# A change to a kernel

A Trainium2 kernel in raw Bass. Each change is traced through the code before it is run; then its result is given, and at the end why.

## The inputs

From the reference program:

~~~python
kernel_name = 'mk_perceiver_d1_seqx_r4_68ec63'
~~~

The reference program's inputs, by name, type and shape:

~~~text
x: float32 [32, 32, 256]
ctx_1024: float32 [32, 257, 256]
mask_Bx1x1xS2_if1: int32 [32, 1, 1, 257]
L0_xattn_Wq: float32 [256, 256]
L0_xattn_bq: float32 [256]
L0_xattn_Wk: float32 [256, 256]
L0_xattn_bk: float32 [256]
L0_xattn_Wv: float32 [256, 256]
L0_xattn_bv: float32 [256]
L0_xattn_Wo: float32 [256, 256]
L0_xattn_bo: float32 [256]
L0_attn_Wq: float32 [256, 256]
L0_attn_Wk: float32 [256, 256]
L0_attn_Wv: float32 [256, 256]
L0_attn_Wo: float32 [256, 256]
L0_attn_bo: float32 [256]
L0_ffn_gate_w: float32 [256, 8]
L0_ffn_w1: float32 [8, 256, 1024]
L0_ffn_w2: float32 [8, 1024, 256]
~~~

## The kernel

This version passes the check below. Parts that the changes do not touch are left out, as marked.

~~~python
from contextlib import ExitStack
import concourse.bass as bass
from concourse import mybir
import numpy as np
ALU = mybir.AluOpType
ACT = mybir.ActivationFunctionType
F32 = mybir.dt.float32
BF16 = mybir.dt.bfloat16
I32 = mybir.dt.int32
X = mybir.AxisListType.X
B, S, D = 32, 32, 256
KEYS = 257
H, DK = 16, 16
E, CAP, HID = 8, 8, 1024
# ... lines 15 to 17 left out
TILES = B // BT
# ... lines 19 to 24 left out
HC = HID // P
NEG = -10000.0
CONSTS = [("ident", P), ("headmask", 8), ("diag", P), ("expand", HG * DK), ("rep", S), ("cos", DK), ("sin", DK),
# ... lines 28 to 34 left out
def tables():
# ... lines 36 to 41 left out
    a["expand"] = (p[:, None] // S == np.arange(HG * DK)[None] // DK)
# ... lines 43 to 45 left out
    a["cos"] = np.repeat(np.cos(ang), 2, axis=1)
    sign = np.where(np.arange(DK) % 2 == 0, -1.0, 1.0)
    a["sin"] = np.repeat(np.sin(ang), 2, axis=1) * sign
# ... lines 49 to 56 left out
    def __init__(self, sem, steps, base=0):
        self.sem, self.n, self.base = sem, len(steps), base
        self.at = {s: k + 1 for k, s in enumerate(steps)}
    def done(self, t, step):
        return t * self.n + (self.base + self.at[step])
# ... lines 62 to 65 left out
def perceiver(nc, a, out):
    ctx = ExitStack()
    with ctx:
# ... lines 69 to 82 left out
        gate = sb("gate", [P, C, E])
# ... lines 84 to 93 left out
        x_all = sb("x_all", [P, TILES, D])
# ... lines 95 to 110 left out
        hT = blocks[:].rearrange("p i (j n) -> p i j n", j=HC)
# ... lines 112 to 122 left out
        x1 = sb("x1", [P, D])
# ... lines 124 to 128 left out
        x2 = sb("x2", [P, D])
        hold = sb("hold", [P, 1])
        xn = sb("xn", [P, D])
# ... lines 132 to 147 left out
        gmx = sb("gmx", [P, 1])
        gex = sb("gex", [P, E])
        gsm = sb("gsm", [P, 1])
        gri = sb("gri", [P, 1])
        gp = sb("gp", [P, E])
        dsp = sb("dsp", [P, E, S])
        cgt = sb("cgt", [P, E, S])
        cge = sb("cge", [P, E, S])
        rank = sb("rank", [P, E])
        sel = sb("sel", [P, E, BT * CAP])
        selw = sb("selw", [P, E, BT * CAP])
        xin = sb("xin", [P, C, E, TILES * BT * CAP])
        selT = sb("selT", [P, TILES, 2, P])
        w1s = [sb(f"w1s{i}", [P, C, HID]) for i in range(2)]
        w2s = [sb(f"w2s{i}", [P, HC, D]) for i in range(2)]
# ... lines 163 to 166 left out
        mbk = [bank(f"mbk{i}") for i in range(2)]
        s_const, s_w, s_x, s_mask = (sem(n) for n in ("s_const", "s_w", "s_x", "s_mask"))
        s_ctx, s_mrow, s_mst = sem("s_ctx"), sem("s_mrow"), sem("s_mst")
        s_w1, s_w2 = ([sem(f"s_w{j}_{i}") for i in range(2)] for j in (1, 2))
# ... lines 171 to 173 left out
        pro_xn = sig("pro_xn", ["xn"])
        pro_xT = sig("pro_xT", ["xT"])
# ... lines 176 to 198 left out
        dve_a = sig("dve_a", ["last", "plus", "norm", "att", "x1"])
        dve_s = sig("dve_s", ["stats", "aggr", "xn", "xT", "cos", "sin0", "sin1", "rope", "scaled", "max", "sub",
                              "sum", "rinv", "probs", "turned", "mask0", "mask1", "sum0", "sum1", "x2", "kept"])
        pool_s = sig("pool_s", ["x1b", "var", "rstd", "kblk0", "kblk1"])
        act_s = sig("act_s", ["v0", "v1", "v2", "v3", "qk", "exp"])
        pe_x = sig("pe_x", ["xT", "qk", "v", "qkT", "scores", "pv", "projected"])
        dve_g = sig("dve_g", ["stats", "aggr", "xn", "xT", "max", "rinv", "p", "spread", "gt", "ge", "gt_m",
                              "ge_m", "both", "rank", "sel", "selw", "xin0", "xin1", "selT"])
        pool_g = sig("pool_g", ["var", "rstd"])
        act_g = sig("act_g", ["exp"])
        pe_g = sig("pe_g", ["xT", "logits", "others", "xin0", "xin1", "selT"])
        EQ = 4
        pe_h = sig("pe_h", [f"h{e}{j}" for e in range(EQ) for j in range(HC // 2)])
        act_h = sig("act_h", [f"h{e}{j}" for e in range(EQ) for j in range(HC // 2)])
# ... lines 213 to 225 left out
        def ring_read(t, s, n):
            u = place[(id(s), n)]
            last, step = uses[u - 2]
            return (last.sem, last.done(t, step)) if u >= 2 else (last.sem, last.whole(t))
# ... lines 230 to 242 left out
        def _(sp):
            sp.dma_start(cst[:], a["consts"]).then_inc(s_const, 16)
            sp.dma_start(mask_i[:], a["mask"]).then_inc(s_mask, 16)
            sp.dma_start(x_all[:], a["x"].rearrange("(t p) d -> p t d", p=P)).then_inc(s_x, 16)
            for dst, n in ((wq, "wq"), (wk, "wk"), (wv, "wv"), (wo, "wo"), (wqkv, "wqkv"), (wo2, "wo2"), (gate, "gate")):
                sp.dma_start(dst[:], a[n].rearrange("(c p) n -> p c n", p=P)).then_inc(s_w, 16)
            sp.dma_start(ctx_last[:], a["ctx_last"].rearrange("(c p) n -> p c n", p=P)).then_inc(s_w, 16)
            sp.dma_start(cols[:], a["cols"].rearrange("p (j c) -> p j c", c=C)).then_inc(s_w, 16)
            for j in range(2):
                sp.dma_start(bo_b[:, j, :], a["bo"][j].partition_broadcast(P)).then_inc(s_w, 16)
            ctx_d = a["ctxT"].rearrange("t (c p) n -> t p c n", p=P)
            def load_tile(t):
                if later(t):
                    sp.wait_ge(pe_v.sem, pe_v.whole(t))
                src = ctx_d[t] if isinstance(t, int) else ctx_d[bass.ds(t, 1)].rearrange("t p c n -> (t p) c n")
                sp.dma_start(ctxT, src).then_inc(s_ctx, 16)
                if later(t):
                    sp.wait_ge(pe_s.sem, pe_s.whole(t))
                sp.dma_start(mrow[0:1, :], terms[bass.ds(t, 1), :]).then_inc(s_mrow, 16)
# ... lines 262 to 269 stand in the diff
            sp.dma_start(a["mask_terms"], mask_b[:]).then_inc(s_mst, 16)
            sp.wait_ge(s_mst, 16)
            sp.wait_ge(pro.sem, pro.done(0, "mrow0"))
            load_tile(0)
            load_expert(0)
            load_expert(1)
            with sp.Fori(1, TILES) as t:
                load_tile(t)
            for e in range(2, E):
                load_expert(e)
            for t in range(TILES):
                sp.wait_ge(dve_f.sem, dve_f.done(t, "f"))
                sp.dma_start(out[t * P:(t + 1) * P, :], fin[:, t % 2, :]).then_inc(s_out[t % 2], 16)
            for i in range(2):
                sp.wait_ge(s_out[i], 16 * TILES // 2)
        @block.tensor
        def _(pe):
# ... lines 287 to 295 left out
            for t in range(TILES):
                pe.wait_ge(pro_xn.sem, pro_xn.done(t, "xn"))
                if t >= 2:
                    pe.wait_ge(pro_xT.sem, pro_xT.done(t - 2, "xT"))
                for c in range(C):
                    m = pe.transpose(mbk[t % 2][:, c * P:(c + 1) * P], xn1[:, t % 2, c * P:(c + 1) * P], ident)
                m.then_inc(pro_t.sem, 1)
                if t % 4 == 3:
                    n = t // 4
                    pe.wait_ge(pro_xT.sem, pro_xT.done(t, "xT"))
# ... lines 306 to 314 left out
            pe.wait_ge(pro_xT.sem, pro_xT.done(TILES - 1, "xT"))
            pe.wait_ge(pro.sem, pro.done(0, "row1"))
            def keys(t, i):
                if later(t) or i >= 2:
                    pe.wait_ge(*ring_read(t, act_k, f"k{i}"))
                c, (o, n) = i // 3, PIECES[i % 3]
                for j in range(C):
                    m = mm(ring_bank(act_k, f"k{i}")[:, 0:n], wk[:, j, c * P:(c + 1) * P], ctxT[:, j, o:o + n],
                           start=(j == 0), stop=(j == C - 1))
                m.then_inc(pe_k.sem, 1)
# ... lines 325 to 353 left out
            def attend(t, p):
                b, c = p // 2, p % 2
                if p == 0:
                    if later(t):
                        pe.wait_ge(dve_a.sem, dve_a.whole(t))
                if p == 4:
                    pe.wait_ge(dve_o.sem, dve_o.done(t, "mask0"))
                pe.wait_ge(turned[p % 2].sem, turned[p % 2].done(t, f"t{p}"))
                pe.wait_ge(dve_v.sem, dve_v.done(t, f"v{b}"))
                for gg in range(2):
                    g = 2 * c + gg
                    for kt in range(KT):
                        m = mm(obk[64 * gg:64 * gg + 64, c * 256 + (b % 2) * P:c * 256 + (b % 2 + 1) * P],
# ... lines 367 to 373 stand in the diff
                for k, r in enumerate((rep_r, rep_p)):
                    for g in range(G):
                        o = k * 256 + (g // 2) * P
# ... lines 377 to 382 stand in the diff
                m.then_inc(pe_e.sem, 1)
            def self_xT(u):
                pe.wait_ge(dve_s.sem, dve_s.done(u, "xn"))
                for c in range(C):
                    m = pe.transpose(mbk[1][:, c * P:(c + 1) * P], xn[:, c * P:(c + 1) * P], ident)
                m.then_inc(pe_x.sem, 1)
            def self_qkv(u):
                pe.wait_ge(dve_s.sem, dve_s.done(u, "xT"))
                for o, n, bk in ((0, 512, mbk[0]), (512, D, mbk[1])):
                    for j in range(C):
                        m = mm(bk[:, 0:n], xT2[:, j, :], wqkv[:, j, o:o + n], start=(j == 0), stop=(j == C - 1))
                    m.then_inc(pe_x.sem, 1)
            def self_qkT(u):
                pe.wait_ge(dve_s.sem, dve_s.done(u, "rope"))
                for j in range(4):
                    m = pe.transpose(mbk[0][:, j * P:(j + 1) * P], rot_a[:, j * P:(j + 1) * P], ident)
                m.then_inc(pe_x.sem, 1)
            def self_scores(u):
                pe.wait_ge(act_s.sem, act_s.done(u, "qk"))
                pe.wait_ge(pool_s.sem, pool_s.done(u, "kblk1"))
                for b in range(BT):
                    for c in range(C):
                        m = mm(mbk[0][S * b:S * b + S, c * 256:(c + 1) * 256], qk2[:, 0, c, S * b:S * b + S],
                               kblk[:, c, b, :], start=True, stop=True)
                m.then_inc(pe_x.sem, 1)
            def self_attend(u):
                pe.wait_ge(dve_s.sem, dve_s.done(u, "turned"))
                pe.wait_ge(act_s.sem, act_s.done(u, "v3"))
                for g in range(G):
                    for b in range(BT):
                        m = mm(mbk[g // 2][64 * (g % 2):64 * (g % 2) + 64, b * P:(b + 1) * P],
                               vz[:, b, g * 64:(g + 1) * 64], pT2[:, g * P:(g + 1) * P], start=True, stop=True)
                m.then_inc(pe_x.sem, 1)
            def self_project(u):
                pe.wait_ge(dve_s.sem, dve_s.done(u, "sum1"))
                for j in range(C):
                    m = mm(mbk[0][:, 0:D], att2[:, j, :], wo2[:, j, :], start=(j == 0), stop=(j == C - 1))
                m.then_inc(pe_x.sem, 1)
            def route_xT(w):
                pe.wait_ge(dve_g.sem, dve_g.done(w, "xn"))
                for c in range(C):
                    m = pe.transpose(mbk[0][:, c * P:(c + 1) * P], xn3[:, c * P:(c + 1) * P], ident)
                m.then_inc(pe_g.sem, 1)
            def route_logits(u, w):
                if u is not None:
                    pe.wait_ge(act_s.sem, act_s.done(u, "v3"))
                pe.wait_ge(dve_g.sem, dve_g.done(w, "xT"))
                for j in range(C):
                    m = mm(mbk[1][:, 0:E], xT3[:, j, :], gate[:, j, :], start=(j == 0), stop=(j == C - 1))
                m.then_inc(pe_g.sem, 1)
            def route_others(w):
                pe.wait_ge(dve_g.sem, dve_g.done(w, "spread"))
                mm(mbk[1][:, 0:E * S], k_("batch_ones"), dsp[:].rearrange("p e s -> p (e s)"),
                   start=True, stop=True).then_inc(pe_g.sem, 1)
            def route_gather(u, w):
                pe.wait_ge(dve_g.sem, dve_g.done(w, "selw"))
                for c in range(C):
                    mm(mbk[1][:, c * 256:(c + 1) * 256], xn3[:, c * P:(c + 1) * P],
                       sel[:].rearrange("p e s -> p (e s)"), start=True, stop=True).then_inc(pe_g.sem, 1)
                if u is not None:
                    pe.wait_ge(dve_s.sem, dve_s.done(u, "scaled"))
                flat = selw[:].rearrange("p e s -> p (e s)")
                for k in range(2):
# ... lines 446 to 497 stand in the diff
            def hidden(r, k, e):
                for j in range(HC // 2):
                    if k:
                        pe.wait_ge(act_h.sem, act_h.done(r, f"h{k - 1}{j}"))
                    for jj in range(2):
                        for c in range(C):
                            o = (2 * j + jj) * P
                            m = mm(hbk[j][:, jj * 256:(jj + 1) * 256], w1s[k % 2][:, c, o:o + P],
                                   xin[:, c, e, :] if isinstance(e, int) else
                                   xin[:, c, bass.ds(e, 1), :].rearrange("p e n -> p (e n)"),
# ... lines 508 to 513 stand in the diff
                else:
                    if later(r):
                        pe.wait_ge(dve_y.sem, dve_y.whole(r))
                for half in range(2):
                    for j in range(HC):
                        m = mm(mbk[k % 2][:, half * D:(half + 1) * D], hT[:, k % 2, j, half * P:(half + 1) * P],
                               w2s[k % 2][:, j, :], start=(j == 0), stop=(j == HC - 1))
# ... lines 521 to 528 stand in the diff
                result(r, EQ - 1)
            with pe.Fori(0, E // EQ) as r:
                experts(r)
            for t in range(TILES):
                pe.wait_ge(dve_y.sem, dve_y.done(1, f"y{EQ - 1}{BT - 1}"))
                if t >= 2:
                    pe.wait_ge(dve_f.sem, dve_f.done(t - 2, "f"))
                for r in range(2):
                    m = mm(mbk[t % 2][:, 0:D], selT[:, t, r, :], ys[:, t, r, :], start=(r == 0), stop=(r == 1))
                m.then_inc(pe_f.sem, 1)
        @block.scalar
        def _(act):
            A = act.activation
            act.wait_ge(s_w, 16 * N_W)
            act.wait_ge(pro.sem, pro.done(0, "bqs"))
            for n in range(2):
                for c in range(C):
                    act.wait_ge(pro_q.sem, pro_q.done(0, f"q{n}{c}"))
                    A(qT[:, c, n * 512:(n + 1) * 512], sbk[c][:], ACT.Identity, bias=bqs[:, c:c + 1],
                      scale=0.25).then_inc(pro_qe.sem, 1)
            def keys(t, i):
                act.wait_ge(pe_k.sem, pe_k.done(t, f"k{i}"))
                c, (o, n) = i // 3, PIECES[i % 3]
                A(kT[:, c, o:o + n], ring_bank(act_k, f"k{i}")[:, 0:n], ACT.Identity,
                  bias=cols[:, 1, c:c + 1]).then_inc(act_k.sem, 1)
            def exps(t, i):
# ... lines 555 to 568 left out
                A(probs[:, p % 2, i % 2, :], sbk[i % 3][:, 0:KEYS], ACT.Exp, bias=nmax[:, i:i + 1],
                  accum_out=rsum[:, g, b:b + 1]).then_inc(act_exp.sem, 1)
            def turn(t, p):
# ... lines 572 to 577 left out
                A(pT[:, p % 2].rearrange("p g n -> p (g n)"), ring_bank(turned[1], f"t{p}")[:], ACT.Copy
                  ).then_inc(turned[1].sem, 1)
            def self_v(u):
                act.wait_ge(pe_x.sem, pe_x.done(u, "v"))
                for b in range(BT):
                    A(vz[S * b:S * b + S, b, :], mbk[1][S * b:S * b + S, 0:D], ACT.Copy).then_inc(act_s.sem, 1)
            def self_qk(u):
                act.wait_ge(pe_x.sem, pe_x.done(u, "qkT"))
                A(qk2[:].rearrange("p k c n -> p (k c n)"), mbk[0][:], ACT.Copy).then_inc(act_s.sem, 1)
            def self_exp(u):
                act.wait_ge(dve_s.sem, dve_s.done(u, "sub"))
                A(ex[:], sc[:], ACT.Exp).then_inc(act_s.sem, 1)
            def body(t, u, w):
# ... lines 591 to 612 stand in the diff
            def experts(r):
                for k in range(EQ):
                    for j in range(HC // 2):
                        act.wait_ge(pe_h.sem, pe_h.done(r, f"h{k}{j}"))
                        A(hT[:, k % 2, 2 * j:2 * j + 2, :].rearrange("p j n -> p (j n)"), hbk[j][:], ACT.Gelu
                          ).then_inc(act_h.sem, 1)
            with act.Fori(0, E // EQ) as r:
                experts(r)
        @block.gpsimd
        def _(pool):
            pool.wait_ge(pro.sem, pro.done(0, "mv"))
# ... lines 624 to 630 left out
            def block_diagonal(dst, src, sig):
                pool.tensor_tensor(dst.rearrange("p b (h q) -> p b h q", h=8),
                                   over(src.rearrange("p (b q) -> p b q", b=BT), 8, 2),
                                   over(over(k_("headmask"), BT, 1), S, 3), ALU.mult).then_inc(sig.sem, 1)
            def queries(t):
                if later(t):
                    pool.wait_ge(pe_s.sem, pe_s.whole(t))
                for c in range(C):
                    src = qT[:, c, bass.ds(t * P, P)]
                    block_diagonal(qblk[:, c], src, pool_q)
            def last(t, i):
                b, g, p = i // G, i % G, i // 2
                pool.wait_ge(act_exp.sem, act_exp.done(t, f"e{i}"))
                if i == 0:
                    if later(t):
                        pool.wait_ge(pe_e.sem, pe_e.whole(t))
                pool.tensor_tensor(rep_p[:, g, b * S:(b + 1) * S], k_("rep"),
                                   probs[:, p % 2, i % 2, KEYS - 1:KEYS].broadcast_to([P, S]), ALU.mult
                                   ).then_inc(pool_last.sem, 1)
            def repeat(t):
                pool.wait_ge(dve_r.sem, dve_r.done(t, "rinv"))
                pool.tensor_tensor(rep_r[:].rearrange("p g (b q) -> p (g b) q", b=BT), over(k_("rep"), G * BT, 1),
# ... lines 653 to 663 stand in the diff
                    pool.wait_ge(dve_s.sem, dve_s.done(u, "aggr"))
# ... lines 665 to 682 stand in the diff
            def step(ins, sig):
                ins.then_inc(sig.sem, 1)
            TT, TS, RED = dve.tensor_tensor, dve.tensor_scalar, dve.tensor_reduce
            dve.wait_ge(s_mask, 16)
            TS(mask_f[:], mask_i[:], 0.0, -3e38, ALU.is_equal, ALU.mult).then_inc(pro.sem, 1)
            dve.wait_ge(pro.sem, pro.done(0, "mask0"))
            TS(mask_b[:], mask_f[:], 4.0, None, ALU.mult).then_inc(pro.sem, 1)
            dve.memset(mrow[:], 0.0).then_inc(pro.sem, 1)
            dve.memset(row0[:], 0.0).then_inc(pro.sem, 1)
            dve.wait_ge(pro.sem, pro.done(0, "row0"))
            dve.memset(row0[0:1, :], 1.0).then_inc(pro.sem, 1)
# ... lines 694 to 696 left out
            TS(bqs[:], cols[:, 0, :], 0.25, None, ALU.mult).then_inc(pro.sem, 1)
            dve.memset(vz[:], 0.0).then_inc(pro.sem, 1)
            dve.wait_ge(s_x, 16)
            for t in range(TILES):
                i = dve.bn_stats(st1[:, t, :], x_all[:, t, :])
# ... lines 702 to 709 left out
            def first_xT(t):
                dve.wait_ge(pro_t.sem, pro_t.done(t, "t"))
                dve.tensor_copy(xT1[:, :, t * P:(t + 1) * P],
                                mbk[t % 2][:, 0:D].rearrange("p (c n) -> p c n", c=C)).then_inc(pro_xT.sem, 1)
            for t in range(TILES):
                if t >= 2:
                    dve.wait_ge(pro_t.sem, pro_t.done(t - 2, "t"))
                TS(xn1[:, t % 2, :], x_all[:, t, :], mv1[:, t, 0:1], rstd1[:, t:t + 1], ALU.subtract, ALU.mult
# ... lines 718 to 724 left out
            dve.wait_ge(pro_xn.sem, pro_xn.done(TILES - 1, "xn"))
            for t in range(TILES):
                TT(x_all[:, t, :], x_all[:, t, :], bo_b[:, 0, :], ALU.add).then_inc(pro_xbo.sem, 1)
# ... lines 728 to 744 left out
                dve.tensor_copy(pT[:, p % 2].rearrange("p g n -> p (g n)"), ring_bank(turned[0], f"t{p}")[:]
                                ).then_inc(turned[0].sem, 1)
            def heads(t, half):
                if half:
                    dve.wait_ge(dve_o.sem, dve_o.done(t, "sum0"))
                else:
                    if later(t):
                        dve.wait_ge(dve_a.sem, dve_a.whole(t))
                dve.wait_ge(pe_o.sem, pe_o.done(t, f"o{4 * half + 3}"))
                TT(masked[:].rearrange("p (m n) -> p m n", m=4), obk[:].rearrange("p (m n) -> p m n", m=4), diag,
                   ALU.mult).then_inc(dve_o.sem, 1)
# ... lines 756 to 762 stand in the diff
                dve.wait_ge(pe_e.sem, pe_e.done(t, "expanded"))
                TT(m8, obk[:, n:2 * n].rearrange("p (cb q) -> p cb q", q=S),
                   over(vlast[:, t].rearrange("p c b -> p (c b)") if isinstance(t, int) else
                        vlast[:, bass.ds(t, 1)].rearrange("p t c b -> p (t c b)"), S, 2), ALU.mult).then_inc(dve_a.sem, 1)
                dve.wait_ge(dve_a.sem, dve_a.done(t, "last"))
                m4 = masked[:, 0:n].rearrange("p (c h n) -> p c h n", c=C, h=2)
                TT(m4, m4, att_u[:].rearrange("p h c n -> p c h n"), ALU.add).then_inc(dve_a.sem, 1)
                dve.wait_ge(dve_a.sem, dve_a.done(t, "plus"))
                TT(masked[:, 0:n], obk[:, 0:n], masked[:, 0:n], ALU.mult).then_inc(dve_a.sem, 1)
# ... lines 772 to 777 stand in the diff
            def norm(sig, t, src, made, at, dst, k, pool_sig):
                dve.wait_ge(made, at)
                dve.bn_stats(st[:, k, :], src).then_inc(sig.sem, 1)
                dve.wait_ge(sig.sem, sig.done(t, "stats"))
                dve.memset(hold[:], 0.0)
                dve.bn_aggr(mv[:, k, :], st[:, k, :]).then_inc(sig.sem, 1)
                dve.wait_ge(pool_sig.sem, pool_sig.done(t, "rstd"))
                dve.wait_ge(sig.sem, sig.done(t, "aggr"))
                TS(dst, src, mv[:, k, 0:1], rstd[:, k:k + 1], ALU.subtract, ALU.mult).then_inc(sig.sem, 1)
            def self_xT(u):
                dve.wait_ge(pe_x.sem, pe_x.done(u, "xT"))
                dve.tensor_copy(xT2[:].rearrange("p c n -> p (c n)"), mbk[1][:, 0:D]).then_inc(dve_s.sem, 1)
            def self_rope(u):
                dve.wait_ge(pe_x.sem, pe_x.done(u, "qk"))
                heads2 = 2 * H
                m = mbk[0][:].rearrange("p (n d) -> p n d", d=DK)
                TT(rot_a[:].rearrange("p (n d) -> p n d", d=DK), m, over(k_("cos"), heads2, 1), ALU.mult
                   ).then_inc(dve_s.sem, 1)
                m2, r2 = (y[:].rearrange("p (n d two) -> p two n d", two=2, d=DK // 2) for y in (mbk[0], rot_b))
                sin2 = k_("sin").rearrange("p (d two) -> p two d", two=2)
                for z in range(2):
                    TT(r2[:, z], m2[:, 1 - z], over(sin2[:, z], heads2, 1), ALU.mult).then_inc(dve_s.sem, 1)
                dve.wait_ge(dve_s.sem, dve_s.done(u, "sin1"))
                TT(rot_a[:], rot_a[:], rot_b[:], ALU.add).then_inc(dve_s.sem, 1)
            def self_softmax_a(u):
                dve.wait_ge(pe_x.sem, pe_x.done(u, "scores"))
                dve.scalar_tensor_tensor(sc[:], mbk[0][:].rearrange("p (h k) -> p h k", h=H), 1.0 / DK,
                                         over(k_("causal"), H, 1), ALU.mult, ALU.add).then_inc(dve_s.sem, 1)
                dve.wait_ge(dve_s.sem, dve_s.done(u, "scaled"))
                RED(mx2[:], sc[:], X, ALU.max).then_inc(dve_s.sem, 1)
                dve.wait_ge(dve_s.sem, dve_s.done(u, "max"))
                TT(sc[:], sc[:], over(mx2[:], S, 2), ALU.subtract).then_inc(dve_s.sem, 1)
            def self_softmax_b(u):
                dve.wait_ge(act_s.sem, act_s.done(u, "exp"))
                RED(sm2[:], ex[:], X, ALU.add).then_inc(dve_s.sem, 1)
                dve.wait_ge(dve_s.sem, dve_s.done(u, "sum"))
                dve.reciprocal(ri2[:], sm2[:]).then_inc(dve_s.sem, 1)
                dve.wait_ge(dve_s.sem, dve_s.done(u, "rinv"))
                TT(pn[:].rearrange("p (h k) -> p h k", h=H), ex[:], over(ri2[:], S, 2), ALU.mult
                   ).then_inc(dve_s.sem, 1)
                dve.wait_ge(dve_s.sem, dve_s.done(u, "probs"))
                dve.transpose(pT2[:], pn[:]).then_inc(dve_s.sem, 1)
            def self_heads(u):
                dve.wait_ge(pe_x.sem, pe_x.done(u, "pv"))
                for c in range(C):
                    TT(masked2[:, c].rearrange("p (b n) -> p b n", b=BT), mbk[c][:].rearrange("p (b n) -> p b n", b=BT),
                       diag, ALU.mult).then_inc(dve_s.sem, 1)
                for c in range(C):
                    dve.wait_ge(dve_s.sem, dve_s.done(u, f"mask{c}"))
                    RED(att2[:, c].rearrange("p (b q) -> p b q", b=BT),
                        masked2[:, c].rearrange("p (b h q) -> p b q h", b=BT, h=HG), X, ALU.add).then_inc(dve_s.sem, 1)
            def self_end(u):
                dve.wait_ge(pe_x.sem, pe_x.done(u, "projected"))
# ... lines 831 to 840 stand in the diff
                TS(gp[:], gex[:], gri[:, 0:1], None, ALU.mult).then_inc(dve_g.sem, 1)
                dve.wait_ge(dve_g.sem, dve_g.done(w, "p"))
                TT(dsp[:], over(gp[:], S, 2), over(k_("rep"), E, 1), ALU.mult).then_inc(dve_g.sem, 1)
            def route_rank(w):
                dve.wait_ge(pe_g.sem, pe_g.done(w, "others"))
                m = mbk[1][:, 0:E * S].rearrange("p (e s) -> p e s", e=E)
                TT(cgt[:], m, over(gp[:], S, 2), ALU.is_gt).then_inc(dve_g.sem, 1)
                TT(cge[:], m, over(gp[:], S, 2), ALU.is_ge).then_inc(dve_g.sem, 1)
                dve.wait_ge(dve_g.sem, dve_g.done(w, "gt"))
                TT(cgt[:], cgt[:], over(k_("after"), E, 1), ALU.mult).then_inc(dve_g.sem, 1)
                dve.wait_ge(dve_g.sem, dve_g.done(w, "ge"))
                TT(cge[:], cge[:], over(k_("before"), E, 1), ALU.mult).then_inc(dve_g.sem, 1)
                dve.wait_ge(dve_g.sem, dve_g.done(w, "ge_m"))
                TT(cgt[:], cgt[:], cge[:], ALU.add).then_inc(dve_g.sem, 1)
                dve.wait_ge(dve_g.sem, dve_g.done(w, "both"))
                RED(rank[:], cgt[:], X, ALU.add).then_inc(dve_g.sem, 1)
                dve.wait_ge(dve_g.sem, dve_g.done(w, "rank"))
                TT(sel[:], over(rank[:], BT * CAP, 2), over(k_("code"), E, 1), ALU.is_equal).then_inc(dve_g.sem, 1)
                dve.wait_ge(dve_g.sem, dve_g.done(w, "sel"))
                TT(selw[:], sel[:], over(gp[:], BT * CAP, 2), ALU.mult).then_inc(dve_g.sem, 1)
            def route_keep(w):
                n = BT * CAP
                for c in range(C):
                    dve.wait_ge(pe_g.sem, pe_g.done(w, f"xin{C - 1}"))
                    dve.tensor_copy(xin[:, c, :, bass.ds(w * n, n)],
                                    mbk[1][:, c * 256:(c + 1) * 256].rearrange("p (e s) -> p e s", e=E)
                                    ).then_inc(dve_g.sem, 1)
                dve.wait_ge(pe_g.sem, pe_g.done(w, "selT"))
# ... lines 869 to 918 stand in the diff
                for k in range(EQ):
                    dve.wait_ge(pe_y.sem, pe_y.done(r, f"y{k}"))
                    for q in range(BT):
                        src = mbk[k % 2][S * q:S * q + S, :].rearrange("p (h n) -> p h n", h=2)
                        dst = ys[S * k:S * k + S, q::BT, bass.ds(r, 1), :].rearrange("p h r n -> p h (r n)")
                        dve.tensor_copy(dst, src).then_inc(dve_y.sem, 1)
            with dve.Fori(0, E // EQ) as r:
                experts(r)
            for t in range(TILES):
                dve.wait_ge(pe_f.sem, pe_f.done(t, "f"))
                if t >= 2:
                    dve.wait_ge(s_out[t % 2], 16 * (t // 2))
                TT(fin[:, t % 2, :], mbk[t % 2][:, 0:D], x_all[:, t, :], ALU.add).then_inc(dve_f.sem, 1)
# ... lines 932 to 962 left out
~~~

## The check

Each version is built for the chip and then run in the instruction-level simulator with its race detector on. The run must end, and the outputs must be finite and agree with the reference within bounds. A version can fail by a data race, a semaphore race, a deadlock, NaN or inf, wrong values, a read of memory that it has not written, or a refusal by the build. The simulator fills memory that was never written with NaN and refuses most reads of bytes that still belong to an earlier tile.

## Change 1, to the kernel above

~~~diff
--- before.py
+++ after.py
@@ -262,8 +262,10 @@
             def load_expert(e):
                 w1_d, w2_d = (a[n].rearrange("e (c p) n -> e p c n", p=P) for n in ("w1", "w2"))
                 if e >= 2:
+                    sp.wait_ge(pe_h.sem, (e - 1) * HC // 2)
+                sp.dma_start(w1s[e % 2][:], w1_d[e]).then_inc(s_w1[e % 2], 16)
+                if e >= 2:
                     sp.wait_ge(pe_y.sem, e - 1)
-                sp.dma_start(w1s[e % 2][:], w1_d[e]).then_inc(s_w1[e % 2], 16)
                 sp.dma_start(w2s[e % 2][:], w2_d[e]).then_inc(s_w2[e % 2], 16)
             terms = a["mask_terms"].rearrange("(t b) k -> t (b k)", b=BT)
             sp.wait_ge(pro.sem, pro.done(0, "mask"))
@@ -367,7 +369,7 @@
                                v[:, b, kt, g * 64:(g + 1) * 64], pT[:, p % 2, gg, kt * P:(kt + 1) * P],
                                start=(kt == 0), stop=(kt == KT - 1))
                 m.then_inc(pe_o.sem, 1)
-            def project(t):
+            def expand(t):
                 pe.wait_ge(pool_e.sem, pool_e.done(t, "rep_r"))
                 pe.wait_ge(pool_last.sem, pool_last.done(t, f"l{H - 1}"))
                 pe.wait_ge(dve_o.sem, dve_o.done(t, "mask1"))
@@ -377,6 +379,7 @@
                         m = mm(obk[64 * (g % 2):64 * (g % 2) + 64, o:o + P], k_("expand"), r[:, g, :],
                                start=True, stop=True)
                 m.then_inc(pe_e.sem, 1)
+            def project(t):
                 pe.wait_ge(dve_a.sem, dve_a.done(t, "att"))
                 for j in range(C):
                     m = mm(obk[:, 0:D], att[:, j, :], wo[:, j, :], start=(j == 0), stop=(j == C - 1))
@@ -446,52 +449,63 @@
                     m = pe.transpose(mbk[0][:, k * P:(k + 1) * P], flat[:, k * P:(k + 1) * P], ident)
                 m.then_inc(pe_g.sem, 1)
             def body(t, u, w):
+                if t is not None:
+                    pe.wait_ge(s_ctx, (t + 1) * 16)
+                    keys(t, 0)
+                if u is not None:
+                    attend(u, 7)
+                if t is not None:
+                    keys(t, 1)
                 if w is not None:
                     route_xT(w)
+                if t is not None:
+                    keys(t, 2)
                 if u is not None:
-                    self_xT(u)
+                    expand(u)
                 if t is not None:
-                    pe.wait_ge(s_ctx, (t + 1) * 16)
-                    for i in range(6):
-                        keys(t, i)
+                    keys(t, 3)
+                    keys(t, 4)
+                if u is not None:
+                    project(u)
+                if t is not None:
+                    keys(t, 5)
                     values(t, 0)
-                if u is not None:
-                    if w is not None:
-                        pe.wait_ge(dve_g.sem, dve_g.done(w, "xT"))
-                    self_qkv(u)
-                if w is not None:
-                    route_logits(u, w)
-                if t is not None:
                     pe.wait_ge(s_mrow, (t + 1) * 16)
                     pe.wait_ge(pool_q.sem, pool_q.done(t, f"q{C - 1}"))
                     pe.wait_ge(act_k.sem, act_k.done(t, "k5"))
-                for p in range(10):
+                for p in range(9):
                     if t is not None:
                         if p < 8:
                             scores(t, 2 * p)
                             scores(t, 2 * p + 1)
                             if p % 2 == 0 and p // 2 + 1 < BT:
                                 values(t, p // 2 + 1)
-                        if 1 <= p < 9:
+                        if p >= 1:
                             turn(t, p - 1)
                         if p >= 2:
                             attend(t, p - 2)
                     if u is not None and p == 0:
+                        self_xT(u)
+                    if u is not None and p == 1:
+                        if w is not None:
+                            pe.wait_ge(dve_g.sem, dve_g.done(w, "xT"))
+                        self_qkv(u)
+                    if w is not None and p == 2:
+                        route_logits(u, w)
+                    if u is not None and p == 3:
                         self_qkT(u)
-                    if w is not None and p == 1:
+                    if w is not None and p == 4:
                         route_others(w)
-                    if u is not None and p == 2:
+                    if u is not None and p == 4:
                         self_scores(u)
-                    if w is not None and p == 3:
+                    if w is not None and p == 5:
                         route_gather(u, w)
-                    if u is not None and p == 5:
+                    if u is not None and p == 7:
                         if w is not None:
                             pe.wait_ge(dve_g.sem, dve_g.done(w, "selT"))
                         self_attend(u)
-                    if u is not None and p == 7:
+                    if u is not None and p == 8:
                         self_project(u)
-                if t is not None:
-                    project(t)
             tiles(pe, body)
             hbk = [sbk[0], sbk[1], sbk[2], ring[0]]
             pe.wait_ge(dve_g.sem, dve_g.done(TILES - 1, "selT"))
@@ -508,6 +522,7 @@
                                    start=(c == 0), stop=(c == C - 1))
                     m.then_inc(pe_h.sem, 1)
             def result(r, k):
+                pe.wait_ge(s_w2[k % 2], r * 32 + 16 * (k // 2 + 1))
                 pe.wait_ge(act_h.sem, act_h.done(r, f"h{k}{HC // 2 - 1}"))
                 if k >= 2:
                     pe.wait_ge(dve_y.sem, dve_y.done(r, f"y{k - 2}{BT - 1}"))
@@ -521,8 +536,7 @@
                 m.then_inc(pe_y.sem, 1)
             def experts(r):
                 for k in range(EQ):
-                    for s in (s_w1, s_w2):
-                        pe.wait_ge(s[k % 2], r * 32 + 16 * (k // 2 + 1))
+                    pe.wait_ge(s_w1[k % 2], r * 32 + 16 * (k // 2 + 1))
                     hidden(r, k, r * EQ + k)
                     if k:
                         result(r, k - 1)
@@ -591,22 +605,22 @@
                 if t is not None:
                     for i in range(6):
                         keys(t, i)
-                if u is not None:
-                    self_v(u)
-                if w is not None:
-                    act.wait_ge(dve_g.sem, dve_g.done(w, "max"))
-                    A(gex[:], mbk[1][:, 0:E], ACT.Exp, bias=gmx[:, 0:1],
-                      accum_out=gsm[:, 0:1]).then_inc(act_g.sem, 1)
-                for p in range(10):
+                for p in range(9):
                     if t is not None:
                         if p < 8:
                             exps(t, 2 * p)
                             exps(t, 2 * p + 1)
-                        if p >= 1 and (p - 1) % 2 == 1 and p - 1 < 8:
+                        if p >= 1 and p % 2 == 0:
                             turn(t, p - 1)
-                    if u is not None and p == 0:
+                    if u is not None and p == 2:
+                        self_v(u)
+                    if w is not None and p == 3:
+                        act.wait_ge(dve_g.sem, dve_g.done(w, "max"))
+                        A(gex[:], mbk[1][:, 0:E], ACT.Exp, bias=gmx[:, 0:1],
+                          accum_out=gsm[:, 0:1]).then_inc(act_g.sem, 1)
+                    if u is not None and p == 4:
                         self_qk(u)
-                    if u is not None and p == 3:
+                    if u is not None and p == 6:
                         self_exp(u)
             tiles(act, body)
             hbk = [sbk[0], sbk[1], sbk[2], ring[0]]
@@ -653,11 +667,15 @@
                                    over(rinv[:].rearrange("p g b -> p (g b)"), S, 2), ALU.mult
                                    ).then_inc(pool_e.sem, 1)
             def body(t, u, w):
+                if u is not None:
+                    repeat(u)
                 if w is not None:
                     pool.wait_ge(dve_g.sem, dve_g.done(w, "aggr"))
                     pool.tensor_tensor(ve[:, 1:2], mv[:, 1, 1:2], eps[:, 0:1], ALU.add).then_inc(pool_g.sem, 1)
                     pool.wait_ge(pool_g.sem, pool_g.done(w, "var"))
                     pool.tensor_tensor(rstd[:, 1:2], ve[:, 1:2], mhalf[:, 0:1], ALU.pow).then_inc(pool_g.sem, 1)
+                if t is not None:
+                    queries(t)
                 if u is not None:
                     pool.wait_ge(dve_a.sem, dve_a.done(u, "x1"))
                     pool.tensor_tensor(x1b[:], x1[:], bo_b[:, 1, :], ALU.add).then_inc(pool_s.sem, 1)
@@ -665,18 +683,14 @@
                     pool.tensor_tensor(ve[:, 0:1], mv[:, 0, 1:2], eps[:, 0:1], ALU.add).then_inc(pool_s.sem, 1)
                     pool.wait_ge(pool_s.sem, pool_s.done(u, "var"))
                     pool.tensor_tensor(rstd[:, 0:1], ve[:, 0:1], mhalf[:, 0:1], ALU.pow).then_inc(pool_s.sem, 1)
-                if t is not None:
-                    queries(t)
                 for p in range(8):
-                    if u is not None and p == 1:
+                    if t is not None:
+                        last(t, 2 * p)
+                        last(t, 2 * p + 1)
+                    if u is not None and p == 4:
                         pool.wait_ge(act_s.sem, act_s.done(u, "qk"))
                         for c in range(C):
                             block_diagonal(kblk[:, c], qk2[:, 1, c, :], pool_s)
-                    if t is not None:
-                        last(t, 2 * p)
-                        last(t, 2 * p + 1)
-                if t is not None:
-                    repeat(t)
             tiles(pool, body)
         @block.vector
         def _(dve):
@@ -756,7 +770,7 @@
                 dve.wait_ge(dve_o.sem, dve_o.done(t, f"mask{half}"))
                 RED(att_u[:, half].rearrange("p c (b q) -> p (c b) q", b=2),
                     masked[:].rearrange("p (m h q) -> p m q h", m=4, h=HG), X, ALU.add).then_inc(dve_o.sem, 1)
-            def cross_end(t):
+            def cross_att(t):
                 n = 2 * P
                 m8 = masked[:, 0:n].rearrange("p (cb q) -> p cb q", q=S)
                 dve.wait_ge(dve_o.sem, dve_o.done(t, "sum1"))
@@ -772,6 +786,7 @@
                 dve.wait_ge(dve_a.sem, dve_a.done(t, "norm"))
                 TT(att[:], masked[:, 0:n].rearrange("p (c n) -> p c n", c=C), over(cols[:, 2, :], P, 2), ALU.add
                    ).then_inc(dve_a.sem, 1)
+            def cross_x1(t):
                 dve.wait_ge(pe_e.sem, pe_e.done(t, "projected"))
                 TT(x1[:], obk[:, 0:D], x_all[:, t, :] if isinstance(t, int) else
                    x_all[:, bass.ds(t, 1), :].rearrange("p t n -> p (t n)"), ALU.add).then_inc(dve_a.sem, 1)
@@ -831,10 +846,11 @@
                 dve.wait_ge(pool_s.sem, pool_s.done(u, "x1b"))
                 TT(x2[:], mbk[0][:, 0:D], x1b[:], ALU.add).then_inc(dve_s.sem, 1)
                 dve.wait_ge(dve_s.sem, dve_s.done(u, "x2"))
-                dve.tensor_copy(x_all[:, bass.ds(u, 1), :].rearrange("p t n -> p (t n)"), x2[:]).then_inc(dve_s.sem, 1)
-            def route_p(w):
+                TS(x_all[:, bass.ds(u, 1), :].rearrange("p t n -> p (t n)"), x2[:], 1.0, None, ALU.mult).then_inc(dve_s.sem, 1)
+            def route_max(w):
                 dve.wait_ge(pe_g.sem, pe_g.done(w, "logits"))
                 RED(gmx[:], mbk[1][:, 0:E], X, ALU.max, negate=True).then_inc(dve_g.sem, 1)
+            def route_p(w):
                 dve.wait_ge(act_g.sem, act_g.done(w, "exp"))
                 dve.reciprocal(gri[:], gsm[:]).then_inc(dve_g.sem, 1)
                 dve.wait_ge(dve_g.sem, dve_g.done(w, "rinv"))
@@ -869,50 +885,53 @@
                 dve.tensor_copy(selT[:, bass.ds(w, 1)].rearrange("p t k n -> p (t k n)"), mbk[0][:, 0:2 * P]
                                 ).then_inc(dve_g.sem, 1)
             def body(t, u, w):
+                if u is not None:
+                    heads(u, 1)
                 if w is not None:
                     norm(dve_g, w, x2[:], dve_s.sem, dve_s.done(w, "x2"), xn3[:], 1, pool_g)
                 if u is not None:
-                    norm(dve_s, u, x1[:], dve_a.sem, dve_a.done(u, "x1"), xn[:], 0, pool_s)
+                    cross_att(u)
                 if w is not None:
                     dve.wait_ge(pe_g.sem, pe_g.done(w, "xT"))
                     dve.tensor_copy(xT3[:].rearrange("p c n -> p (c n)"), mbk[0][:, 0:D]).then_inc(dve_g.sem, 1)
                 if u is not None:
-                    self_xT(u)
+                    cross_x1(u)
+                    norm(dve_s, u, x1[:], dve_a.sem, dve_a.done(u, "x1"), xn[:], 0, pool_s)
                 if t is not None:
                     values(t, 0)
-                if u is not None:
-                    self_rope(u)
-                if w is not None:
-                    route_p(w)
-                for p in range(10):
+                for p in range(9):
                     if t is not None:
                         if p < 8:
                             maxima(t, 2 * p)
                             maxima(t, 2 * p + 1)
                             if p % 2 == 0 and p // 2 + 1 < BT:
                                 values(t, p // 2 + 1)
-                        if p >= 1 and (p - 1) % 2 == 0 and p - 1 < 8:
+                        if p >= 1 and p % 2 == 1:
                             turn(t, p - 1)
                         if p == 6:
                             heads(t, 0)
                         if p == 8:
                             dve.wait_ge(act_exp.sem, act_exp.done(t, f"e{H - 1}"))
                             dve.reciprocal(rinv[:], rsum[:]).then_inc(dve_r.sem, 1)
+                    if u is not None and p == 0:
+                        self_xT(u)
+                    if u is not None and p == 2:
+                        self_rope(u)
                     if w is not None and p == 2:
+                        route_max(w)
+                    if w is not None and p == 3:
+                        route_p(w)
+                    if w is not None and p == 4:
                         route_rank(w)
-                    if u is not None and p == 3:
+                    if u is not None and p == 5:
                         self_softmax_a(u)
-                    if w is not None and p == 4:
+                    if w is not None and p == 6:
                         route_keep(w)
-                    if u is not None and p == 4:
+                    if u is not None and p == 6:
                         self_softmax_b(u)
-                    if u is not None and p == 6:
+                    if u is not None and p == 8:
                         self_heads(u)
-                    if u is not None and p == 8:
                         self_end(u)
-                if t is not None:
-                    heads(t, 1)
-                    cross_end(t)
             tiles(dve, body)
             dve.memset(hold[:], 0.0).then_inc(dve_y.sem, dve_y.base)
             def experts(r):
~~~

### Trace

1. Hunks in order.
 - `load_expert`: `w1s` reload gated by `pe_h`, `w2s` by `pe_y`.
 - PE `project` split into `expand` and `project`; both use `obk`.
 - PE `body`: `attend(u, 7)`, `expand(u)`, `project(u)` move into the next trip among the keys. The p loop is 9 long, and the self and route stages on `mbk` shift.
 - The `s_w2` wait moves into `result`.
 - ACT: `self_v`, the gate Exp, `self_qk` and `self_exp` shift.
 - Pool: `repeat(u)` first, `queries(t)` earlier, kblk at p 4.
 - DVE: `cross_end` split; `heads(u, 1)`, `cross_att`, `cross_x1` move to the next trip; self and route stages shift; `route_max` is separated; a `TS` by 1.0 replaces a copy.

2. Experts. HC = 1024/128 = 8, so `(e - 1) * HC // 2` is 4(e-1). For e=2 this is 4: h00 to h03 of expert 0, the last reads of `w1s[0]`. For e=5 it is 16, all of trip r=0; for e=7 it is 24, expert 5 done. `pe_h` is built by `sig` with no base shown. `w2s[e % 2]` still waits `pe_y` at e-1, after result e-2. Can two loads of one slot mix increments on `s_w1`? PE waited for the earlier 16 before the hidden stage that released the slot, so no. `result(r, k)` waits `s_w2[k % 2]` at r*32+16*(k//2+1): r=0 gives 16,16,32,32 and r=1 gives 48,48,64,64. This covers every read of `w2s`, including `result(r, EQ - 1)`.

3. The `obk` chain over a middle trip, t=3, u=2, w=1. `attend(2, 7)` waits for t7 and v3 of tile 2, made in the previous trip (ACT `turn` at p=8 gives turns 1, 3, 5, 7 on p 2, 4, 6, 8). DVE `heads(2, 1)` waits o7; `expand(2)` waits "mask1", rep_r and l15; `cross_att(2)` waits "expanded"; `project(2)` waits "att"; `cross_x1(2)` waits "projected". Then `attend(3, 0)` waits `dve_a.whole(3)`, 15 increments, so x1 of tile 2 has been read from the bank. Each handover of `obk` has its wait.

4. Could the start of that trip deadlock? PE: keys 0, attend(u,7), keys 1, route_xT(w), keys 2, expand, keys 3 and 4, project, keys 5, values 0. DVE: heads(u,1), norm w, cross_att, xT3 copy, cross_x1, norm u, values 0. Pool: repeat(u), norm w, queries, x1b and norm u. ACT: the six key evacuations, needing only PE. `repeat(u)` needs rinv, made at DVE p=8 in the previous trip. `norm w` needs x2(w), also from that trip. route_xT needs xn(w), which DVE makes after mask1 and Pool's rstd, neither behind route_xT. Expand needs mask1, already issued; DVE's cross_att needs expand, which PE reaches once keys 2 gets its ring bank from ACT. `queries(t)` needs `pe_s.whole(t)`, earlier tiles only. No cycle appears.

5. Does ring order survive? PE still issues k0..k5, v0, then v1, t0, v2 with t1, and so on; attend, expand and route stages use other banks. The list `uses` is left out, but this order did not change. On wrap, `last.whole(t)` refers to the turns of earlier tiles, evacuated at DVE p=7 and ACT p=8.

6. The p loop, cross-engine, in turn.
 - p 0: PE self_xT to `mbk[1]` waits xn(u); DVE copies it at its p 0.
 - p 1: PE self_qkv waits dve_g xT and dve_s xT.
 - p 2: DVE rope and route_max; ACT self_v after exps(4,5) and turn 1; PE route_logits waits v3. ACT's turn 1 needs PE's t1, issued before route_logits. DVE's route_max needs only logits, and maxima(4,5) precede it, so ACT is not starved.
 - p 3: PE qkT waits rope; ACT exp waits max; DVE route_p waits that exp after maxima(6,7).
 - p 4: PE route_others waits spread from DVE p 3; ACT self_qk; Pool kblk after l8 and l9, whose e8 and e9 come before self_qk on ACT; PE self_scores waits kblk1. Its scores(8,9) were issued first.
 - p 5: route_gather waits selw (DVE p 4), then "scaled" (DVE p 5, which needs only self_scores).
 - p 6: attend(4) waits mask0; DVE heads(t,0) waits o3, PE p 5. route_keep and softmax_b need PE p 5 and ACT self_exp at p 6, which needs "sub" from DVE p 5.
 - p 7, p 8: self_attend waits selT and turned; self_project waits sum1 and self_end follows.
 No wait points ahead to something queued behind it.

7. Bank reuse in `mbk`. `mbk[0]`: xT(w) read, then qkv (waits xT), rope, qkT (waits rope), ACT read, scores (waits "qk"), "scaled", selT (waits scaled), read, pv (waits selT), mask, project (waits sum1), x2. Next route_xT waits xn, which waits x2. `mbk[1]`: xT(u) read, v (waits xT), v3, logits (waits v3), max then exp, others (waits spread, behind exp), gt and ge, gather (waits selw), xin copies, pv (waits selT, behind both copies on DVE), mask1, next self_xT behind xn. The PSUM page warns that two engines on one bank and quadrant collide; here each pair is ordered, reads included, since exp waits "max".

8. SBUF reuse created by the overlap. `rep_p`: last(t, 0) waits `pe_e.whole(t)`, so expand(u) has read it. `rep_r`: repeat(u) is after last(u,0), which waited the earlier expand. `rsum`: are ACT's exps(t, 0) able to overwrite before `reciprocal` of u reads? That reciprocal feeds repeat(u), then expand(u), then DVE's "expanded" wait, ahead of maxima(t, 0); exps need those maxima (their own waits are left out). `pT[:, 1]` and `v` of tile u: the new readers, attend(u,7), precede PE's t1 and v0 in PE order, and the Trainium skill's TensorE page says matmuls complete in program order. DVE also waits o7 first. `x1`, `x1b`: Pool writes x1b after x1(u), which DVE issues after x2(u-1) was waited. `x2`: self_end(u) writes at p 8, after xn3 was consumed through the pe_g xT wait. `masked`, `att_u`: heads(t,0) waits `dve_a.whole(t)`.

9. Ends. t=0: u and w are None, so no attend of a previous tile. Last trips with t None: attend(7,7), expand and project run without keys; self stages proceed; then w=7 alone, where route_logits skips v3. u as a loop expression is handled by `isinstance` in `cross_att` and `cross_x1`. The `TS` with 1.0, None, mult has the form of the bqs line; x2 was waited before it, and float32 times 1.0 is exact.

10. Unseen: tiles(), the waits inside exps, turn and values, and the aliases behind `blocks` and `ctxT`. Nothing printed shows a conflict through them. The riskiest new access is attend(u, 7) into `obk` within the next trip, closed by `pe.wait_ge(dve_a.sem, dve_a.whole(t))` before the following attend and by "mask1" before expand. The forecast is a pass, with hidden aliasing as the residual risk.

Verdict before the run: it passes the check (chance of passing: 80 in 100).

### Result

The version passed the check.

## Why change 1 passed

A near version deadlocked:

~~~text
DeadlockException: Deadlock detected!
simulate(): machine quiescent with 17 timeline(s) still parked — deadlock:
  Core 0: DVE waits for ACT, ACT waits for DVE.
  The program has branches, so an instruction said to be still to come may never run.
  Core 0: DVE is stuck at I-2471 (Reciprocal, kernel.py:854): act_g (Sem147) is 0 and must be >= 1. ACT I-1645 (Activation, kernel.py:619) would add 1, but comes 5 instructions after I-1632, where ACT is stuck; 2 more instructions would add to it.
[cut]
~~~

From that version to this one:

~~~diff
--- before.py
+++ after.py
@@ -495,5 +495,5 @@
                     if u is not None and p == 3:
                         self_qkT(u)
-                    if w is not None and p == 3:
+                    if w is not None and p == 4:
                         route_others(w)
                     if u is not None and p == 4:
@@ -847,8 +847,9 @@
                 TT(x2[:], mbk[0][:, 0:D], x1b[:], ALU.add).then_inc(dve_s.sem, 1)
                 dve.wait_ge(dve_s.sem, dve_s.done(u, "x2"))
-                dve.tensor_copy(x_all[:, bass.ds(u, 1), :].rearrange("p t n -> p (t n)"), x2[:]).then_inc(dve_s.sem, 1)
-            def route_p(w):
+                TS(x_all[:, bass.ds(u, 1), :].rearrange("p t n -> p (t n)"), x2[:], 1.0, None, ALU.mult).then_inc(dve_s.sem, 1)
+            def route_max(w):
                 dve.wait_ge(pe_g.sem, pe_g.done(w, "logits"))
                 RED(gmx[:], mbk[1][:, 0:E], X, ALU.max, negate=True).then_inc(dve_g.sem, 1)
+            def route_p(w):
                 dve.wait_ge(act_g.sem, act_g.done(w, "exp"))
                 dve.reciprocal(gri[:], gsm[:]).then_inc(dve_g.sem, 1)
@@ -918,4 +919,6 @@
                         self_rope(u)
                     if w is not None and p == 2:
+                        route_max(w)
+                    if w is not None and p == 3:
                         route_p(w)
                     if w is not None and p == 4:
~~~

It holds because the gate softmax is cut in two on DVE. `route_max(w)` is issued at p 2, and `route_p(w)`, which opens with `act_g.done(w, "exp")`, only at p 3, after `maxima(t, 6)` and `maxima(t, 7)`. ACT issues the gate Exp at p 3, behind `exps(t, 6)` and `exps(t, 7)`, which take their bias from `nmax`; their printed body shows that operand, though the wait itself is left out.

In the near version one function held both halves and ran at p 2. DVE then waited for the Exp before it had issued maxima 6 and 7, while ACT could not get past the exps that need them. The message fits: DVE is stuck at the `Reciprocal` I-2471 with act_g at 0 of 1, and the Exp I-1645 comes 5 instructions after I-1632, where ACT is stuck. That I-1632 is one of those two exps is likely; the message does not name it.

The rule comes from the code and the message: each queue runs in order, so a wait must not stand before work that its own signaller needs. The move of `route_others` to p 4 does not break this cycle, and the `TS` by 1.0 writes the same values.

On a chip. No chip run of this version is shown, and a pass in the simulator leaves that open.

The trace in hindsight. The forecast was right. Step 6 decided it: "DVE route_p waits that exp after maxima(6,7)" is the order that the near version lacked. Step 10 ranked `attend(u, 7)` into `obk` as the riskiest access; that handover is closed, but the near failure lay in the gate Exp.

Recounted: 4(e-1) gives 4, 16 and 24 for experts 2, 5 and 7; the weight waits are 16, 16, 32, 32, then 48, 48, 64, 64; five steps over three tiles give 15.

Steps 5, 8 and 10 leaned on the omitted `uses`, the waits of exps and the aliases; step 2 on the omitted `sig`. The pass settles these for the checker only.

To carry over. When stages are moved between slots of a software pipeline, check each wait on another engine against what that engine must finish first in its own queue, and confirm that the waiting engine has already issued every input to that earlier work.
